# A change to a kernel

A Trainium2 kernel in raw Bass for eight cores. Each change is traced through the code before it is run; then its result is given, and at the end why.

## The inputs

From the reference program:

~~~python
kernel_name = 'mk_decoder_preln_d2_seqx_r8_25a1ff'
~~~

The reference program's inputs, by name, type and shape, before any split over the cores:

~~~text
x: float32 [16, 256, 128]
ctx_1024: float32 [16, 64, 128]
itok_BxSx64_0_2047: int32 [16, 256, 64]
mask_Bx1xSxS2_fk1: float32 [16, 1, 256, 64]
L0_attn_Wkv: float32 [128, 2048]
L0_attn_bkv: float32 [2048]
L0_attn_Wq: float32 [128, 1024]
L0_attn_bq: float32 [1024]
L0_attn_Wp: float32 [1024, 128]
L0_attn_bp: float32 [128]
L0_xattn_W_q: float32 [128, 128]
L0_xattn_W_kv_down: float32 [128, 128]
L0_xattn_W_kv_up: float32 [256, 128]
L0_xattn_W_out: float32 [128, 128]
L0_ffn_ln_scale: float32 [128]
L0_ffn_ln_bias: float32 [128]
L0_ffn_gate_w: float32 [8, 128]
L0_ffn_Wg: float32 [8, 128, 256]
L0_ffn_Wu: float32 [8, 128, 256]
L0_ffn_Wd: float32 [8, 256, 128]
L0_ffn_sWg: float32 [128, 256]
L0_ffn_sWu: float32 [128, 256]
L0_ffn_sWd: float32 [256, 128]
L1_attn_f_in_w: float32 [644, 128]
L1_attn_f_conv_w: float32 [384, 4]
L1_attn_f_conv_b: float32 [384]
L1_attn_f_dt_bias: float32 [4]
L1_attn_f_A_log: float32 [4]
L1_attn_f_Dp: float32 [4]
L1_attn_f_norm_w: float32 [256]
L1_attn_f_out_w: float32 [128, 256]
L1_attn_b_in_w: float32 [644, 128]
L1_attn_b_conv_w: float32 [384, 4]
L1_attn_b_conv_b: float32 [384]
L1_attn_b_dt_bias: float32 [4]
L1_attn_b_A_log: float32 [4]
L1_attn_b_Dp: float32 [4]
L1_attn_b_norm_w: float32 [256]
L1_attn_b_out_w: float32 [128, 256]
L1_xattn_W_q: float32 [128, 1024]
L1_xattn_W_k: float32 [128, 1024]
L1_xattn_W_v: float32 [128, 1024]
L1_xattn_W_o: float32 [1024, 128]
L1_ffn_gate_w: float32 [128, 8]
L1_ffn_gate_b: float32 [8]
L1_ffn_expert_w: float32 [8, 128, 128]
L1_ffn_expert_b: float32 [8, 128]
~~~

## The kernel

This version passes the check below. Parts that the changes do not touch are left out, as marked.

~~~python
from contextlib import ExitStack
import concourse.bass as bass
from concourse import mybir
F32 = mybir.dt.float32
F32R = mybir.dt.float32r
I32 = mybir.dt.int32
BF16 = mybir.dt.bfloat16
ALU = mybir.AluOpType
ACT = mybir.ActivationFunctionType
AX = mybir.AxisListType.X
LN_EXP = "natural_log_exp_and_others"
NCORES = 8
P = 128
BALL, S, D = 16, 256, 128
B = BALL // NCORES
U = S // P
NT = B * U
TOK = NT * P
K = 64
EPS = 1e-5
class Scope:
    def __init__(self, nc, stack, prefix, sems):
        self.nc, self.stack, self.prefix, self.sems = nc, stack, prefix, sems
    def sb(self, name, shape, dt=F32):
        return self.stack.enter_context(self.nc.sbuf_tensor(f"{self.prefix}_{name}", shape, dt))
    def ps(self, name, shape, dt=F32):
        return self.stack.enter_context(self.nc.psum_tensor(f"{self.prefix}_{name}", shape, dt))
    def sem(self, name):
        self.sems.append(self.nc.alloc_semaphore(f"{self.prefix}_{name}"))
        return self.sems[-1]
def bcast(ap, n, where):
    return ap.unsqueeze(where).to_broadcast(list(ap.shape[:where]) + [n] + list(ap.shape[where:]))
def product(pe, out, lhsT, rhs):
# ... lines 34 to 39 stand in the diff
        self.eps = m.sb("eps", [P, 1])
        self.n_counted = self.n_norms = 0
    def set_eps(self, pool):
        pool.memset(self.eps[:, :], EPS).then_inc(self.eps_ready, 1)
class Norm:
    def __init__(self, m, name, n, sems):
        self.n, self.sems = n, sems
        self.stats = m.sb(f"{name}_stats", [P, n, 6])
        self.mv = m.sb(f"{name}_mean_var", [P, n, 2])
        self.ln = m.sb(f"{name}_ln_var", [P, n])
        self.rstd = m.sb(f"{name}_rstd", [P, n])
        self.base = sems.n_counted
        sems.n_counted += 2 * n
        sems.n_norms += 1
        self.nth = sems.n_norms
    def count(self, dve, x, t):
        dve.bn_stats(self.stats[:, t, :], x).then_inc(self.sems.counted, 1)
# ... lines 57 to 60 left out
    def invert(self, act):
        if self.nth == 1:
            act.wait_ge(self.sems.eps_ready, 1)
        act.wait_ge(self.sems.counted, self.base + 2 * self.n)
        act.activation(self.ln[:, :], self.mv[:, :, 1], ACT.Ln, bias=self.sems.eps[:, 0:1]).then_inc(self.sems.inverted, 1)
        act.wait_ge(self.sems.inverted, 2 * self.nth - 1)
        act.activation(self.rstd[:, :], self.ln[:, :], ACT.Exp, scale=-0.5).then_inc(self.sems.inverted, 1)
# ... lines 68 to 71 left out
class Weights:
    def __init__(self, m, dram, groups):
        self.m, self.dram, self.groups = m, dram, groups
        self.loaded = {group: m.sem(f"{group}_loaded") for group in groups}
        self.on_chip = {n: m.sb(f"w_{n}", list(dram[n].shape), dram[n].dtype) for names in groups.values() for n in names}
    def __getitem__(self, name):
        return self.on_chip[name]
    def start(self, sp, group):
        for name in self.groups[group]:
            every = tuple(slice(None) for _ in self.dram[name].shape)
            sp.dma_start(self.on_chip[name][every], self.dram[name]).then_inc(self.loaded[group], 16)
    def wait(self, eng, group):
        eng.wait_ge(self.loaded[group], 16 * len(self.groups[group]))
def row_counter(m, w, bias):
# ... lines 86 to 135 left out
    def unpack(dve):
# ... lines 137 to 148 left out
        dve.tensor_scalar(bias[:, :, :], named, 0.0, NEVER, ALU.is_equal, ALU.mult).then_inc(counted, 1)
# ... lines 150 to 152 left out
    def finish_bias(dve):
        dve.wait_ge(logged, 1)
        dve.wait_ge(counted, 2)
        dve.tensor_tensor(bias[:, :, :], bias[:, :, :], log, ALU.add).then_inc(counted, 1)
        dve.wait_ge(counted, 3)
    return count_rows, unpack, take_logs, finish_bias
def self_attention(nc, block, stack, x, ident, w, sems, own_norm, all_norm, next_norm, bias):
    H, HD = 16, 64
    HP = H // 2
    Q = B * H
    PP = P // BALL
    NALL = S // PP
    NCH = len(all_norm)
    CT = NALL // NCH
    HT = NALL // U
    NTURN = NALL // 4
    NSTEP = HT // 2
    SCALE = 1.0 / HD**0.5
    m = Scope(nc, stack, "sa", sems)
    xall = m.sb("x_all", [P, NALL, D])
    xallT = m.sb("x_all_T", [D, NALL, P])
# ... lines 174 to 179 stand in the diff
    oT = qk[:, :, :, :, :].rearrange("d s b h e -> d (s b h e)").rearrange("d (b h s) -> d b h s", b=B, h=H)
    count_rows, unpack_counts, take_logs, finish_bias = row_counter(m, w, bias)
    with ExitStack() as until_queries:
        early = Scope(nc, until_queries, "sa", sems)
        wqT, wkT = early.sb("wqT", [P, HP, D]), early.sb("wkT", [P, HP, D])
        xnT = early.sb("xnT", [D, 2, NT * P], F32R)
        ah = early.sb("a_halves", [D, 2, 4, 4, D], F32R)
    mh = m.sb("m_heads", [D, 4, 4, D])
    probsT = m.sb("probsT", [P, U, HT, 2 * Q])
    shifted = m.sb("shifted", [P, 2 * HT, BALL])
    probs = m.sb("probs", [P, 2 * HT, BALL])
    rowmax = m.sb("rowmax", [P, 2 * HT])
    rowsum = m.sb("rowsum", [P, 2 * HT])
    rinv = m.sb("rinv", [P, 2 * HT])
    HALVES = 2
    IN = HT // HALVES
    ps_o = m.ps("ps_o", [P, 4, 512])
    ps_s = [m.ps(f"ps_s{u}", [P, 512]) for u in range(2)]
    ps_x = [m.ps(f"ps_x{n}", [P, 512]) for n in range(2)]
    own_ready, own_turned, own_high, own_low = (m.sem(n) for n in ("own_ready", "own_turned", "own_high", "own_low"))
    a_mm, a_high, a_low, qbias_mm, qbias_ready = (m.sem(n) for n in ("a_mm", "a_high", "a_low", "qbias_mm", "qbias_ready"))
    crow_mm, crow_ready, q_mm, q_ready, m_mm, m_ready = (m.sem(n) for n in ("crow_mm", "crow_ready", "q_mm", "q_ready", "m_mm", "m_ready"))
# ... lines 202 to 215 stand in the diff
    def o_view(u, half, k):
        at = P * u + PP * IN * half
        return oT[:, :, :, at : at + PP * IN].rearrange("d b h (i k e) -> d k (b h) i e", k=PP // 2, e=2)[:, k, :, :, :]
    def o_bank(u, half, k):
        return psum_bank[o_banks[u][half][k]].rearrange("d (i e q) -> d q i e", e=2, q=Q)
    OWN_TILES = 5
    def normalise(eng, n, tiles, ready):
        for g in tiles:
            tile = xall[:, CT * n + g, :]
            all_norm[n].tile(eng, tile, tile, g).then_inc(ready, 1)
    @block.sync
# ... lines 227 to 234 stand in the diff
            if name not in ("own", "sa_bq"):
# ... lines 236 to 241 stand in the diff
        for n in range(NCH):
            all_norm[n].ready(pool)
# ... lines 244 to 270 stand in the diff
            if last >= OWN_TILES:
                pe.wait_ge(xn_pool, (CT - OWN_TILES) * n + last + 1 - OWN_TILES)
            if j >= 2:
                pe.wait_ge(xallT_ready, j - 1)
            else:
                pe.wait_ge(qbias_ready, 1)
# ... lines 277 to 309 stand in the diff
                    for e in range(2):
                        s2, i_all = PP // 2 * (HT * u + i) + k, HT * u + i
                        mm = pe.matmul(ps_s[u][Q * k : Q * k + Q, BALL * (2 * i + e) : BALL * (2 * i + e) + BALL],
                                       qk[:, s2, :, :, e].rearrange("d b h -> d (b h)"),
                                       xallT[:, i_all, BALL * (2 * k + e) : BALL * (2 * k + e) + BALL],
# ... lines 315 to 361 stand in the diff
                for k in range(4):
                    rows, i_u = slice(2 * BALL * k, 2 * BALL * k + 2 * BALL), IN * half + i
                    mm = pe.matmul(psum_bank[o_banks[u][half][k]][:, 2 * Q * i : 2 * Q * i + 2 * Q], xall[rows, HT * u + i_u, :],
                                   probsT[rows, u, i_u, :], start=True, stop=True)
# ... lines 366 to 371 stand in the diff
                at_bank, at = place(h)
                mm = pe.matmul(y, oT[:, b, h, P * u : P * u + P], mh[:, at_bank, at, :], start=False, stop=(n == H - 1))
            if b == B - 1:
# ... lines 375 to 380 stand in the diff
        project(0, 1)
        project(1, 0)
        project(1, 1)
    @block.scalar
    def _(act):
        act.preload_act_table_set(LN_EXP)
        own_norm.invert(act)
        act.wait_ge(own_turned, 1)
        act.activation(xnT[:, 0, :], ps_s[1][:, :], ACT.Copy).then_inc(own_high, 1)
# ... lines 390 to 456 stand in the diff
    @block.vector
    def _(dve):
        w.wait(dve, "own")
        for t in range(NT):
            own_norm.count(dve, x[:, t, :], t)
        own_norm.finish(dve)
        own_norm.ready(dve)
        for t in range(NT):
            own_norm.tile(dve, xn[:, t, :], x[:, t, :], t).then_inc(own_ready, 1)
        def statistics(n):
            dve.wait_ge(all_loaded[n], 16)
            for g in range(CT):
                all_norm[n].count(dve, xall[:, CT * n + g, :], g)
            all_norm[n].finish(dve)
        def apply(n):
            all_norm[n].ready(dve)
            normalise(dve, n, range(OWN_TILES), xn_ready)
        def split_a(n):
            dve.wait_ge(a_high, n + 1)
            dve.tensor_tensor(ah[:, 1, n, :, :], ps_o[:, n, :].rearrange("p (c d) -> p c d", d=D), ah[:, 0, n, :, :],
# ... lines 477 to 494 stand in the diff
            if u:
                dve.wait_ge(soft, 6 * u)
# ... lines 497 to 502 stand in the diff
            dve.reciprocal(rinv[:, :], rowsum[:, :]).then_inc(soft, 1)
            dve.wait_ge(soft, 6 * u + 4)
            dve.wait_ge(zeroed, 2)
            if u:
                dve.wait_ge(probsT_ready, u)
            for e in range(2):
                pick = lambda ap: ap.rearrange("p (i e) t -> p i e t", e=2)[:, :, e, :]
                dve.tensor_tensor(spread[:, :, e, e, :], pick(probs[:, :, :]),
                                  pick(bcast(rinv[:, :], BALL, 2)), ALU.mult).then_inc(soft, 1)
            dve.wait_ge(soft, 6 * u + 6)
            dve.transpose(probsT[:, u, :, :].rearrange("p i (e q) -> p i e q", e=2),
                          spread[:, :, :, :, :].rearrange("p i e f t -> p i e (f t)")).then_inc(probsT_ready, 1)
        def add(u):
            dve.wait_ge(projected, u + 1)
            some = slice(B * u, B * u + B)
            dve.tensor_tensor(x[:, some, :], x[:, some, :], psum_bank[y_bank[u]][:, 0 : B * D].rearrange("p (b d) -> p b d", b=B),
# ... lines 519 to 529 left out
class ExpertHalves:
    def __init__(self, keep, w):
        self.raw = [w["ge_wg"], w["ge_wu"]]
        _, self.experts, f = w.dram["ge_wg"].shape
# ... lines 534 to 538 left out
        self.parts = [(n, slice(e, e + 3)) for e in range(0, self.experts, 3) for n in range(2)]
# ... lines 540 to 552 left out
    def copy_high(self, act, i):
        n, some = self.parts[i]
        act.activation(self.halves[n][:, 0, some, :], self.raw[n][:, some, :], ACT.Copy).then_inc(self.high, 1)
    def subtract(self, pool, i):
        n, some = self.parts[i]
        pool.wait_ge(self.high, i + 1)
        pool.tensor_tensor(self.halves[n][:, 1, some, :], self.raw[n][:, some, :], self.halves[n][:, 0, some, :], ALU.subtract).then_inc(self.low, 1)
class CrossContext:
    H, HD = 16, 64
    HP = H // 2
    SCALE = 1.0 / HD**0.5
    def __init__(self, keep, w):
        self.w = w
        self.keyed = keep.sb("keyed", [D, B, self.H, K])
        self.valued = keep.sb("valued", [P, B, self.HP, D])
        self.mask = keep.sb("mask_scaled", [P, NT, K])
    def begin(self, m):
        self.blocks = {n: m.sb(f"{n}_blocks", [P, B, self.HP, 2, K]) for n in ("key", "value")}
# ... lines 571 to 580 left out
    def project(self, pe, which):
# ... lines 582 to 586 left out
        for c in range(self.HP):
# ... lines 588 to 591 left out
    def copy_blocks(self, act, which, half):
        act.wait_ge(self.zeroed, 2)
        act.wait_ge(self.project_mm, (2 if which == "value" else 0) + half + 1)
        for e in range(2):
            rows = slice(K * e, K * e + K)
            src = self.banks[half][rows, :].rearrange("p (c b k) -> p c b k", c=4, b=B)
            act.activation(self.blocks[which][rows, :, 4 * half : 4 * half + 4, e, :].rearrange("p b c k -> p c b k"), src,
                           ACT.Copy).then_inc(self.block_ready, 1)
    def fold(self, pe, j):
# ... lines 601 to 608 left out
        else:
            b, half = (j - 4) // 2, (j - 4) % 2
            for i in range(4):
                c = 4 * half + i
# ... lines 613 to 615 left out
    def copy_folded(self, act, j):
        act.wait_ge(self.fold_mm, j + 1)
        bank = self.banks[j % 2]
        if j < 4:
            op = act.activation(self.keyed[:, :, 4 * j : 4 * j + 4, :].rearrange("p b (c e) k -> p c b (e k)", c=2),
                                bank[:, :].rearrange("p (c b k) -> p c b k", c=2, b=B), ACT.Copy, scale=self.SCALE)
        else:
            b, half = (j - 4) // 2, (j - 4) % 2
            op = act.activation(self.valued[:, b, 4 * half : 4 * half + 4, :], bank[:, :].rearrange("p (c d) -> p c d", d=D), ACT.Copy)
        op.then_inc(self.folded, 1)
def gathered_attention(nc, block, stack, x, ident, w, sems, norm, next_norm, bias, halves, cross):
    H, HD = 16, 8
    HP, VW = H // 2, 2 * (HD + 1)
    SCALE = 1.0 / HD**0.5
    HK = H * K
# ... lines 631 to 633 left out
    keys = m.sb("keys", [P, B, H, K])
    vals = m.sb("vals", [P, B, HP, VW])
    xn = m.sb("xn", [P, B, U, D])
    xnT = m.sb("xnT", [P, B, U * P])
    qT = m.sb("qT", [P, B, U * P])
    logits = m.sb("logits", [P, 2, H, K])
    rowmax = m.sb("rowmax", [P, 2, H])
    shifted = m.sb("shifted", [P, 2, H, K])
    probs = m.sb("probs", [P, 2, HK])
    probsT = m.sb("probsT", [P, 2, HP, P])
    rinv = m.sb("rinv", [P, 2, HP, 2])
    o = m.sb("o", [P, U, D])
    oT = m.sb("oT", [P, U, P])
    ps_s = m.ps("ps_s", [P, H, K])
    ps_p = m.ps("ps_p", [P, HP, P])
    ps_m = m.ps("ps_m", [P, 512])
    ps_o = m.ps("ps_o", [P, 512])
# ... lines 651 to 653 left out
    ps_q = [ps_m[:, 0 : U * P], ps_o[:, 0 : U * P]]
    ctx_mm, ctx_ready, key_mm, key_ready = (m.sem(n) for n in ("ctx_mm", "ctx_ready", "key_mm", "key_ready"))
    val_mm, val_ready, keys_ready, ones_ready = (m.sem(n) for n in ("val_mm", "val_ready", "keys_ready", "ones_ready"))
    xn_ready, xn_turned, xnT_ready, q_mm, qT_ready = (m.sem(n) for n in ("xn_ready", "xn_turned", "xnT_ready", "q_mm", "qT_ready"))
    scored, logits_ready, max_ready, shifted_ready = (m.sem(n) for n in ("scored", "logits_ready", "max_ready", "shifted_ready"))
# ... lines 659 to 663 left out
    def _(pool):
        w.wait(pool, "ga")
        w.wait(pool, "ge")
        for h2 in range(2):
            col = vals[:, :, :, h2 * (HD + 1) + HD].rearrange("p b c -> p (b c)")
            pool.tensor_copy(col, bcast(pmask[:, h2], B * HP, 1)).then_inc(ones_ready, 1)
        cross.zero(pool)
        pool.wait_ge(key_ready, 1)
        for b in range(B):
            pool.tensor_tensor(keys[:, b, :, :], bcast(kT[:, b, :], H, 1), bcast(hmask[:, :], K, 2), ALU.mult).then_inc(keys_ready, 1)
# ... lines 674 to 677 left out
    def _(pe):
# ... lines 679 to 686 left out
        halves.gate_bias(pe, ps_o)
        def turn_x(b):
            pe.wait_ge(xn_ready, U * b + U)
            if b:
                pe.wait_ge(xnT_ready, b)
            for u in range(U):
                mm = pe.transpose(ps_p[:, 4 * b + u, :], xn[:, b, u, :], ident[:, :])
            mm.then_inc(xn_turned, 1)
        def queries(b):
            pe.wait_ge(xnT_ready, b + 1)
            if b:
                pe.wait_ge(halves.gbias_ready, 1)
            pe.matmul(ps_q[b], w["ga_qT"][:, :], xnT[:, b, :], start=True, stop=True).then_inc(q_mm, 1)
        def scores(n):
            b, u = n // U, n % U
            if n:
                pe.wait_ge(logits_ready, n)
            else:
                pe.wait_ge(val_ready, 1)
                pe.wait_ge(ones_ready, 2)
            if u == 0:
                pe.wait_ge(qT_ready, b + 1)
                pe.wait_ge(keys_ready, b + 1)
            for half in range(2):
                mm = pe.matmul(ps_s[:, 8 * half : 8 * half + 8, :], qT[:, b, P * u : P * u + P], keys[:, b, 8 * half : 8 * half + 8, :],
                               start=True, stop=True)
            mm.then_inc(scored, 1)
        def turn_probs(n):
# ... lines 715 to 717 left out
            for c in range(HP):
                mm = pe.transpose(ps_p[:, c, :], probs[:, n % 2, P * c : P * c + P], ident[:, :])
                if c % 4 == 3:
                    mm.then_inc(probs_turned, 1)
        def attend(n):
# ... lines 723 to 725 left out
            for c in range(HP):
                mm = pe.matmul(ps_o[:, VW * c : VW * c + VW], probsT[:, n % 2, c, :], vals[:, n // U, c, :], start=True, stop=True)
            mm.then_inc(attended, 1)
        def turn_o(b):
            pe.wait_ge(o_ready, U * b + U)
            if b:
                pe.wait_ge(x_out, b)
            for u in range(U):
                mm = pe.transpose(ps_m[:, P * u : P * u + P], o[:, u, :], ident[:, :])
            mm.then_inc(o_turned, 1)
        def project(b):
            pe.wait_ge(oT_ready, b + 1)
            for u in range(U):
                mm = pe.matmul(ps_m[:, 256 + P * u : 256 + P * u + P], oT[:, u, :], w["ga_outT"][:, :], start=True, stop=True)
            mm.then_inc(projected, 1)
        for b in range(B):
            turn_x(b)
            queries(b)
        scores(0)
        cross.project(pe, "value")
        scores(1)
        cross.fold(pe, 0)
        turn_probs(0)
        scores(2)
# ... lines 750 to 752 left out
        scores(3)
# ... lines 754 to 769 left out
    def _(act):
        act.wait_ge(ctx_mm, 1)
        for e in range(2):
            act.activation(cT[:, :, e, :], ps_m[:, 0 : B * K].rearrange("p (b k) -> p b k", b=B), ACT.Copy).then_inc(ctx_ready, 1)
        act.wait_ge(key_mm, 1)
        act.activation(kT[:, :, :], ps_s[:, 0:B, :], ACT.Copy).then_inc(key_ready, 1)
        norm.invert(act)
        w.wait(act, "ge")
        halves.copy_high(act, 0)
        for b in range(B):
            act.wait_ge(xn_turned, b + 1)
            act.activation(xnT[:, b, :].rearrange("p (u q) -> p u q", u=U), ps_p[:, 4 * b : 4 * b + U, :], ACT.Copy).then_inc(xnT_ready, 1)
            act.wait_ge(q_mm, b + 1)
            act.activation(qT[:, b, :], ps_q[b], ACT.Copy, scale=SCALE).then_inc(qT_ready, 1)
        for half in range(2):
            cross.copy_blocks(act, "key", half)
        halves.copy_high(act, 1)
        for half in range(2):
            cross.copy_blocks(act, "value", half)
        def exp(n):
# ... lines 790 to 792 left out
            act.activation(probs[:, n % 2, :], shifted[:, n % 2, :, :].rearrange("p h k -> p (h k)"), ACT.Exp).then_inc(exp_ready, 1)
        def copy_probs(n):
            if n >= 2:
                act.wait_ge(attended, n - 1)
            for half in range(2):
                act.wait_ge(probs_turned, 2 * n + half + 1)
                act.activation(probsT[:, n % 2, 4 * half : 4 * half + 4, :], ps_p[:, 4 * half : 4 * half + 4, :], ACT.Copy).then_inc(probsT_ready, 1)
        def copy_o(b):
            act.wait_ge(o_turned, b + 1)
            act.activation(oT[:, :, :], ps_m[:, 0:256].rearrange("p (u q) -> p u q", u=U), ACT.Copy).then_inc(oT_ready, 1)
# ... lines 803 to 816 left out
        copy_o(0)
# ... lines 818 to 822 left out
        copy_o(1)
        cross.copy_folded(act, 7)
    @block.vector
    def _(dve):
# ... lines 827 to 830 left out
        for b in range(B):
            for u in range(U):
                norm.tile(dve, xn[:, b, u, :], x[:, B * u + b, :], B * u + b).then_inc(xn_ready, 1)
        halves.copy_gate_bias(dve, ps_o)
        dve.wait_ge(val_mm, 1)
        dst = vals[:, :, :, :].rearrange("p b c (e w) -> p (b c) e w", e=2)[:, :, :, 0:HD]
        src = ps_v.rearrange("p b (c e d) -> p (b c) e d", e=2, d=HD)
        dve.tensor_tensor(dst, src, bcast(bcast(pmask[:, :], HD, 2), B * HP, 1), ALU.mult).then_inc(val_ready, 1)
        def shift(n):
            b, u = n // U, n % U
            dve.wait_ge(scored, n + 1)
# ... lines 842 to 844 left out
            dve.tensor_tensor(logits[:, n % 2, :, :], ps_s[:, :, :], bcast(bias[:, B * u + b, :], H, 1), ALU.add).then_inc(logits_ready, 1)
            dve.wait_ge(logits_ready, n + 1)
            dve.tensor_reduce(rowmax[:, n % 2, :], logits[:, n % 2, :, :], AX, ALU.max).then_inc(max_ready, 1)
            dve.wait_ge(max_ready, n + 1)
            dve.tensor_tensor(shifted[:, n % 2, :, :], logits[:, n % 2, :, :], bcast(rowmax[:, n % 2, :], K, 2),
                              ALU.subtract).then_inc(shifted_ready, 1)
        def divide(n):
            u = n % U
            dve.wait_ge(attended, n + 1)
            if n >= U:
                dve.wait_ge(o_turned, n // U)
            out = ps_o[:, 0 : HP * VW].rearrange("p (c e w) -> p c e w", c=HP, e=2)
            dve.reciprocal(rinv[:, n % 2, :, :], out[:, :, :, HD]).then_inc(rinv_ready, 1)
            dve.wait_ge(rinv_ready, n + 1)
            dve.tensor_tensor(o[:, u, :].rearrange("p (c e d) -> p c e d", c=HP, e=2), out[:, :, :, 0:HD],
                              bcast(rinv[:, n % 2, :, :], HD, 3), ALU.mult).then_inc(o_ready, 1)
        def add(b):
            dve.wait_ge(projected, b + 1)
            view = x[:, :, :].rearrange("p (u b) d -> p u b d", u=U)[:, :, b, :]
            dve.tensor_tensor(view, view, ps_m[:, 256:512].rearrange("p (u d) -> p u d", u=U), ALU.add).then_inc(x_out, 1)
            dve.wait_ge(x_out, b + 1)
            for u in range(U):
# ... lines 867 to 877 left out
def gated_experts(nc, block, stack, x, ident, w, sems, norm, next_norm, halves):
# ... lines 879 to 887 left out
    xnT = m.sb("xnT", [D, TOK])
# ... lines 889 to 897 left out
    xn_ready, xn_turned = m.sem("xn_ready"), m.sem("xn_turned")
# ... lines 899 to 902 left out
    def _(pe):
# ... lines 904 to 906 left out
        mm.then_inc(xn_turned, 1)
        pe.wait_ge(xnT_ready, 1)
        for t in range(NT):
            mm = pe.matmul(ps_l[:, E * t : E * t + E], xnT[:, P * t : P * t + P], gateS[:, :], start=True, stop=True)
        mm.then_inc(logits_mm, 1)
        pe.wait_ge(xT_low, 1)
        def up(e, c):
# ... lines 914 to 916 left out
            for raw, bank in zip((wgs, wus), ps_u[c]):
                product(pe, bank[:, :], lambda half: raw[:, half, e, P * c : P * c + P], lambda half: xT[:, half, :]).then_inc(up_mm, 1)
# ... lines 919 to 934 left out
    def _(act):
        norm.invert(act)
# ... lines 937 to 940 left out
        act.wait_ge(xn_turned, 1)
        act.activation(xnT[:, :], ps_u[0][0][:, :], ACT.Copy).then_inc(xnT_ready, 1)
        act.activation(xT[:, 0, :], ps_u[0][0][:, :], ACT.Copy).then_inc(xT_high, 1)
# ... lines 944 to 953 left out
    def _(dve):
# ... lines 955 to 965 left out
        dve.tensor_tensor(xT[:, 1, :], xnT[:, :], xT[:, 0, :], ALU.subtract).then_inc(xT_low, 1)
# ... lines 967 to 1042 left out
INNER, STATE, TAPS, HEADS = 256, 64, 4, 4
HEADDIM = INNER // HEADS
CONV = INNER + 2 * STATE
def state_space(nc, block, stack, x, ident, w, sems, norm, next_norm):
# ... lines 1047 to 1053 left out
    xnT = m.sb("xnT", [D, TOK])
    pad = m.sb("padded", [P, DIRS, CH, B, S + TAPS - 1])
    acc = m.sb("convolved", [P, DIRS, CH, B, S])
    xs = m.sb("xs", [P, DIRS, CH, B, S])
# ... lines 1058 to 1060 left out
    sc = m.sb("scores", [P, DIRS, NT, P])
# ... lines 1062 to 1083 left out
    padded, xn_ready, xn_turned, xnT_ready = (m.sem(n) for n in ("padded", "xn_ready", "xn_turned", "xnT_ready"))
# ... lines 1085 to 1098 left out
    hole = lambda d: S if d else 0
# ... lines 1100 to 1104 left out
    def tile(v, q):
        d, b = v // B, v % B
        return d, U * b + (1 - q if d else q)
    @block.gpsimd
    def _(pool):
# ... lines 1110 to 1134 left out
    def _(pe):
# ... lines 1136 to 1139 left out
        mm.then_inc(xn_turned, 1)
        pe.wait_ge(xnT_ready, 1)
        def project(d):
            win = w[f"{dirs[d]}_in"]
            for c in range(CH):
# ... lines 1145 to 1147 left out
                pe.matmul(ps_in[c][:, :], win[:, INNER + P * c : INNER + P * c + P], xnT[:, :], start=True, stop=True).then_inc(in_mm, 1)
            for g in range(NT):
                if d and g % 2 == 0:
                    pe.wait_ge(z_ready, 2 * (d - 1) + g // 2 + 1)
                mm = pe.matmul(ps_z[g // 2][:, INNER * (g % 2) : INNER * (g % 2) + INNER], xnT[:, P * g : P * g + P], win[:, 0:INNER], start=True, stop=True)
                if g % 2:
                    mm.then_inc(z_mm, 1)
        def project_dt():
            for g in range(NT):
                mm = pe.matmul(ps_dt[:, DIRS * HEADS * g : DIRS * HEADS * (g + 1)], xnT[:, P * g : P * g + P], w["ss_dt_in"][:, :], start=True, stop=True)
# ... lines 1158 to 1267 left out
    def _(act):
        norm.invert(act)
        act.wait_ge(xn_turned, 1)
        act.activation(xnT[:, :], banks[7][:, :], ACT.Copy).then_inc(xnT_ready, 1)
# ... lines 1272 to 1276 left out
        act.activation(small[:, 4, :, :, :], small[:, 3, :, :, :], ACT.Ln, bias=1.0).then_inc(a_sem, 1)
        act.preload_act_table(ACT.Silu)
        act.wait_ge(padded, DIRS)
        def copy_projections(d):
            for c in range(CH):
                act.wait_ge(in_mm, CH * d + c + 1)
                act.activation(pad[:, d, c, :, first(d) : first(d) + S], ps_in[c][:, :].rearrange("p (b s) -> p b s", b=B), ACT.Copy).then_inc(in_ready, 1)
                act.activation(acc[:, d, c, :, :], ps_in[c][:, :].rearrange("p (b s) -> p b s", b=B), ACT.Identity,
                               scale=conv_w(d)[:, c, TAPS - 1 : TAPS], bias=conv_b(d)[:, c : c + 1]).then_inc(own_tap, 1)
# ... lines 1286 to 1291 left out
        def copy_c(d):
            act.wait_ge(c_mm, d + 1)
            act.activation(cs[:, d, :], ps_c[:, :], ACT.Copy).then_inc(c_ready, 1)
        def copy_turned(d, g):
            act.wait_ge(turned_in, NT * d + g + 1)
            act.activation(xb[:, d, g, :], ps_turned[d][g % 2][:, 0 : INNER + STATE], ACT.Copy).then_inc(xb_ready, 1)
# ... lines 1298 to 1319 left out
        def copy_state(v):
# ... lines 1321 to 1323 left out
            act.activation(st[:, :], ps_s[0:STATE, 0:INNER], ACT.Copy).then_inc(state_ready, 1)
        def square(v, q):
# ... lines 1326 to 1332 left out
            act.activation(yT[:, q, :, :], ps_t[q][:, 0:INNER].rearrange("p (c j) -> p c j", c=2), ACT.Copy).then_inc(yT_ready, 1)
        def copy_out(v, q):
            d, g = tile(v, q)
            act.wait_ge(out_mm, 2 * v + q + 1)
            act.activation(y_out[:, d, g, :], ps_t[q][:, INNER : INNER + D], ACT.Copy).then_inc(out_ready, 1)
# ... lines 1338 to 1364 left out
    def _(dve):
# ... lines 1366 to 1371 left out
        def convolve(d):
            for c in range(CH):
                dve.wait_ge(in_ready, CH * d + c + 1)
                dve.wait_ge(own_tap, CH * d + c + 1)
                for n in range(TAPS - 1):
                    at = TAPS - 1 - n if d else n
# ... lines 1378 to 1477 left out
class ThresholdExperts:
# ... lines 1479 to 1481 left out
    def __init__(self, m, x, ident, w, norms, small, large):
# ... lines 1483 to 1487 left out
        self.xnT = m.sb("te_xnT", [D, NT, P])
# ... lines 1489 to 1493 left out
        self.xn_ready, self.xn_turned, self.xnT_ready = (m.sem(f"te_{n}") for n in ("xn_ready", "xn_turned", "xnT_ready"))
# ... lines 1495 to 1499 left out
    def some(self, g):
        return slice(self.G * g, self.G * g + self.G)
    def store(self, sp, out_dram, stored):
        for t in range(NT):
            sp.wait_ge(self.x_out, t + 1)
            sp.dma_start(out_dram[:, t, :], self.x[:, t, :]).then_inc(stored, 16)
        sp.wait_ge(stored, 16 * NT)
    def turn(self, pe, g):
# ... lines 1508 to 1510 left out
        mm.then_inc(self.xn_turned, 1)
# ... lines 1512 to 1532 left out
    def invert(self, act, g):
        self.norms[g].invert(act)
    def copy_turned(self, act, g):
        act.wait_ge(self.xn_turned, g + 1)
        act.activation(self.xnT[:, self.some(g), :], self.ps_t[g][:, 0 : self.G * P].rearrange("p (t q) -> p t q", q=P), ACT.Copy).then_inc(self.xnT_ready, 1)
    def exp(self, act, g):
        act.wait_ge(self.gated, self.STEPS * g + 3)
        act.activation(self.gt[:, 2, self.some(g), :], self.gt[:, 1, self.some(g), :], ACT.Exp).then_inc(self.gate_exp, 1)
    def copy_weights(self, act, g):
        act.wait_ge(self.turned, g + 1)
        act.activation(self.wT[:, self.some(g), :], self.ps_l[g][0 : self.E, P : P + self.G * P].rearrange("p (t q) -> p t q", q=P), ACT.Copy).then_inc(self.wT_ready, 1)
    def statistics(self, dve, g):
        self.norms[g].finish(dve)
# ... lines 1546 to 1549 left out
    def gate(self, dve, g):
# ... lines 1551 to 1575 left out
        dve.tensor_tensor(self.weight[:, self.some(g), :], gt(4), bcast(gs(5), E, 2), ALU.mult).then_inc(gated, 1)
# ... lines 1577 to 1598 left out
def cross_attention(nc, block, stack, x, ident, w, sems, norm, next_norms, cross, out_dram, stored):
    H, HP = cross.H, cross.HP
    m = Scope(nc, stack, "xa", sems)
    xn = m.sb("xn", [P, NT, D])
    xnT = m.sb("xnT", [D, NT, P])
    rowmax = m.sb("rowmax", [P, 2, H])
    shifted = m.sb("shifted", [P, 2, H, K])
    probs = m.sb("probs", [P, 2, H, K])
    rowsum = m.sb("rowsum", [P, 2, H])
    rinv = m.sb("rinv", [P, 2, H])
    normed = m.sb("normed", [P, 2, H * K])
    probsT = m.sb("probsT", [P, HP, P])
# ... lines 1611 to 1614 left out
    xn_ready, xn_turned, xnT_ready = (m.sem(n) for n in ("xn_ready", "xn_turned", "xnT_ready"))
    scored, max_ready, shifted_ready = (m.sem(n) for n in ("scored", "max_ready", "shifted_ready"))
# ... lines 1617 to 1630 left out
    def _(pool):
# ... lines 1632 to 1634 left out
    def _(pe):
# ... lines 1636 to 1640 left out
        def scores(n):
            for half in range(2):
                mm = pe.matmul(ps_s[n % 2][:, 8 * half : 8 * half + 8, :], xnT[:, n, :], cross.keyed[:, n % B, 8 * half : 8 * half + 8, :],
                               start=False, stop=True)
            mm.then_inc(scored, 1)
# ... lines 1646 to 1665 left out
        mm.then_inc(xn_turned, 1)
# ... lines 1667 to 1689 left out
    def _(act):
        norm.invert(act)
        act.wait_ge(xn_turned, 1)
        act.activation(xnT[:, :, :], ps_y[0][:, :].rearrange("p (t q) -> p t q", t=NT), ACT.Copy).then_inc(xnT_ready, 1)
        def exp(n):
# ... lines 1695 to 1697 left out
            act.activation(probs[:, n % 2, :, :], shifted[:, n % 2, :, :], ACT.Exp).then_inc(exp_ready, 1)
        def copy_probs(n):
            if n:
                act.wait_ge(attended, n)
            for half in range(2):
                act.wait_ge(probs_turned, 2 * n + half + 1)
                act.activation(probsT[:, 4 * half : 4 * half + 4, :], ps_a[half], ACT.Copy).then_inc(probsT_ready, 1)
# ... lines 1705 to 1720 left out
    def _(dve):
# ... lines 1722 to 1725 left out
        def shift(n):
            i = n % 2
            dve.wait_ge(scored, n + 1)
            if n >= 2:
                dve.wait_ge(exp_ready, n - 1)
            dve.tensor_reduce(rowmax[:, i, :], ps_s[i][:, :, :], AX, ALU.max).then_inc(max_ready, 1)
            dve.wait_ge(max_ready, n + 1)
            dve.tensor_tensor(shifted[:, i, :, :], ps_s[i][:, :, :], bcast(rowmax[:, i, :], K, 2), ALU.subtract).then_inc(shifted_ready, 1)
        def invert(n):
            i = n % 2
            dve.wait_ge(exp_ready, n + 1)
            if n >= 2:
                dve.wait_ge(rinv_ready, n - 1)
                dve.wait_ge(normed_ready, n - 1)
            dve.tensor_reduce(rowsum[:, i, :], probs[:, i, :, :], AX, ALU.add).then_inc(summed, 1)
            dve.wait_ge(summed, n + 1)
            dve.reciprocal(rinv[:, i, :], rowsum[:, i, :]).then_inc(rinv_ready, 1)
# ... lines 1743 to 1773 left out
    def _(sp):
# ... lines 1775 to 1787 left out
def decoder(nc, dram, out_dram):
    sems = []
    with ExitStack() as stack:
# ... lines 1791 to 1796 left out
        all_norm = [Norm(m, f"all{n}", S * BALL // P // 4, norm_sems) for n in range(4)]
# ... lines 1798 to 1808 left out
        bias = m.sb("row_bias", [P, NT, K])
# ... lines 1810 to 1820 left out
def kernel(**inp):
# ... lines 1822 to 1878 left out
    dram = {n: nc.dram_tensor(f"in_{n}", v.shape, mybir.dt.from_np(v.dtype), kind="ExternalInput").ap() for n, v in maps[0].items()}
# ... lines 1880 to 1884 left out
~~~

## The check

Each version is built for the chip and then run in the instruction-level simulator with its race detector on. The run must end, and the outputs must be finite and agree with the reference within bounds. A version can fail by a data race, a semaphore race, a deadlock, NaN or inf, wrong values, a read of memory that it has not written, or a refusal by the build. The simulator fills memory that was never written with NaN and refuses most reads of bytes that still belong to an earlier tile.

## Change 1, to the kernel above

~~~diff
--- before.py
+++ after.py
@@ -34,6 +34,9 @@
     for n, (a, b) in enumerate(((0, 1), (1, 0), (0, 0))):
         mm = pe.matmul(out, lhsT(a), rhs(b), start=(n == 0), stop=(n == 2))
     return mm
+def keep_busy(pe, out, operand, n):
+    for _ in range(n):
+        pe.matmul(out, operand, operand, start=True, stop=True)
 class NormSems:
     def __init__(self, m):
         self.counted, self.inverted, self.eps_ready = m.sem("counted"), m.sem("inverted"), m.sem("eps_ready")
@@ -174,6 +177,7 @@
     xn = m.sb("xn", [P, NT, D])
     qbias = m.sb("q_bias", [D, H])
     one = m.sb("one", [1, P])
+    idle = m.sb("idle_operand", [P, P])
     crow = m.sb("const_row", [1, D])
     qk = m.sb("queries", [D, S // 2, B, H, 2])
     spread = m.sb("spread", [P, HT, 2, 2, BALL])
@@ -202,14 +206,18 @@
     xn_ready, xn_pool, xn_turned, xallT_ready, zeroed = (m.sem(n) for n in ("xn_ready", "xn_pool", "xn_turned", "xallT_ready", "zeroed"))
     scored, soft, exp_ready, probsT_ready = (m.sem(n) for n in ("scored", "soft", "exp_ready", "probsT_ready"))
     attended, o_copied, projected, x_out = (m.sem(n) for n in ("attended", "o_copied", "projected", "x_out"))
-    qk_loaded = m.sem("qk_loaded")
+    qk_loaded, idle_ready, xallT_late = m.sem("qk_loaded"), m.sem("idle_ready"), m.sem("xallT_late")
     all_loaded = [m.sem(f"x_all_loaded{n}") for n in range(NCH)]
     psum_bank = [ps_o[:, n, :] for n in range(4)] + [ps_s[0][:, :], ps_s[1][:, :], ps_x[0][:, :], ps_x[1][:, :]]
     o_banks = [[(0, 1, 2, 3), (6, 7, 4, 0)], [(2, 3, 4, 5), (6, 7, 0, 2)]]
     y_bank = [1, 3]
-    q_banks = [[4, 5, 4, 5] + [0, 1, 4, 5] * 3, [0, 1, 5, 2] * 4]
+    Q_BANKS = ((4, 5, 0, 1), (0, 1, 2))
+    M_BANKS = (3, 5)
+    CROW_BANK = 3
     def q_bank(u, n):
-        return psum_bank[q_banks[u][n]]
+        return psum_bank[Q_BANKS[u][n % len(Q_BANKS[u])]]
+    def m_bank(n):
+        return psum_bank[M_BANKS[n % 2]]
     def place(h):
         return 2 * (h // 2 // 4) + h % 2, h // 2 % 4
     heads = sorted(range(H), key=place)
@@ -227,8 +235,9 @@
     def _(sp):
         w.start(sp, "own")
         w.start(sp, "sa_bq")
-        sp.dma_start(wqT[:, :, :], w.dram["sa_wqT"]).then_inc(qk_loaded, 16)
-        sp.dma_start(wkT[:, :, :], w.dram["sa_wkT"]).then_inc(qk_loaded, 16)
+        for half in (slice(0, HP // 2), slice(HP // 2, HP)):
+            sp.dma_start(wqT[:, half, :], w.dram["sa_wqT"][:, half, :]).then_inc(qk_loaded, 16)
+            sp.dma_start(wkT[:, half, :], w.dram["sa_wkT"][:, half, :]).then_inc(qk_loaded, 16)
         for n in range(NCH):
             sp.dma_start(xall[:, CT * n : CT * n + CT, :], w.dram["x_all"][:, CT * n : CT * n + CT, :]).then_inc(all_loaded[n], 16)
         for name in w.groups:
@@ -236,6 +245,7 @@
                 w.start(sp, name)
     @block.gpsimd
     def _(pool):
+        pool.memset(idle[:, :], 0.0).then_inc(idle_ready, 1)
         own_norm.sems.set_eps(pool)
         pool.memset(one[:, :], 1.0).then_inc(zeroed, 1)
         pool.memset(spread[:, :, :, :, :], 0.0).then_inc(zeroed, 1)
@@ -244,27 +254,31 @@
             normalise(pool, n, range(OWN_TILES, CT), xn_pool)
     @block.tensor
     def _(pe):
+        pe.wait_ge(idle_ready, 1)
+        keep_busy(pe, ps_x[1][:, 0:P], idle[:, :], 14)
         w.wait(pe, "own")
         pe.wait_ge(own_ready, NT)
         for t in range(NT):
             mm = pe.transpose(ps_s[1][:, P * t : P * t + P], xn[:, t, :], ident[:, :])
         mm.then_inc(own_turned, 1)
+        keep_busy(pe, ps_x[1][:, 0:P], idle[:, :], 4)
         w.wait(pe, "sa_bq")
         bq = w["sa_bq"]
-        pe.wait_ge(qk_loaded, 32)
         def fold_queries(n):
             for h in heads[4 * n : 4 * n + 4]:
                 r, c = HD * (h % 2), h // 2
                 bank, at = place(h)
                 mm = pe.matmul(ps_o[:, bank, P * at : P * at + P], wqT[r : r + HD, c, :], wkT[r : r + HD, c, :], start=True, stop=True)
             mm.then_inc(a_mm, 1)
+        pe.wait_ge(qk_loaded, 32)
         fold_queries(0)
         fold_queries(1)
+        pe.wait_ge(qk_loaded, 64)
+        fold_queries(2)
+        fold_queries(3)
         for c in range(HP):
             mm = pe.matmul(ps_x[0][:, 2 * c : 2 * c + 2], wkT[:, c, :], bq[:, c, :], start=True, stop=True)
         mm.then_inc(qbias_mm, 1)
-        fold_queries(2)
-        fold_queries(3)
         def turn(j):
             n, last = 4 * j // CT, (4 * j + 3) % CT
             pe.wait_ge(xn_ready, OWN_TILES * n + min(OWN_TILES, last + 1))
@@ -277,33 +291,41 @@
             for g in range(4):
                 mm = pe.transpose(ps_x[j % 2][:, P * g : P * g + P], xall[:, 4 * j + g, :], ident[:, :])
             mm.then_inc(xn_turned, 1)
-        def queries(u, n):
-            at_bank, at = place(heads[n])
-            pe.wait_ge(a_low, 4 if u else max(at_bank + 1, 2 if n >= 4 else 1))
-            if u:
-                pe.wait_ge(q_ready, H + n - 3 if n >= 4 else H)
-            elif n >= 2:
-                pe.wait_ge(q_ready, n - 1 if n < 8 else n - 3)
-            product(pe, q_bank(u, n)[:, 0 : B * P], lambda half: ah[:, half, at_bank, at, :],
-                    lambda half: xnT[:, half, B * P * u : B * P * u + B * P]).then_inc(q_mm, 1)
+        def queries(u, some):
+            for n in some:
+                at_bank, at = place(heads[n])
+                back = len(Q_BANKS[u])
+                pe.wait_ge(a_low, at_bank + 1 if u == 0 else 4)
+                if u == 0 and n in (2, 3):
+                    pe.wait_ge(a_low, n - 1)
+                elif n >= back:
+                    pe.wait_ge(q_ready, H * u + n - back + 1)
+                elif u:
+                    pe.wait_ge(q_ready, H)
+                product(pe, q_bank(u, n)[:, 0 : B * P], lambda half: ah[:, half, at_bank, at, :],
+                        lambda half: xnT[:, half, B * P * u : B * P * u + B * P]).then_inc(q_mm, 1)
         wvT, wp, bv, bp = w["sa_wvT"], w["sa_wp"], w["sa_bv"], w["sa_bp"]
         def fold_values(n):
             if n == 0:
                 w.wait(pe, "sa_vp")
+                pe.wait_ge(a_low, 4)
+            if n == 1:
+                pe.wait_ge(q_ready, H)
             if n >= 2:
                 pe.wait_ge(m_ready, n - 1)
             for i in range(4 * n, 4 * n + 4):
                 h = heads[i]
                 r, c = HD * (h % 2), h // 2
                 at_bank, at = place(h)
-                mm = pe.matmul(ps_o[:, 3 * (n % 2), P * at : P * at + P], wvT[r : r + HD, c, :], wp[r : r + HD, c, :], start=True, stop=True)
+                mm = pe.matmul(m_bank(n)[:, P * at : P * at + P], wvT[r : r + HD, c, :], wp[r : r + HD, c, :], start=True, stop=True)
             mm.then_inc(m_mm, 1)
         def fold_bias():
             pe.wait_ge(zeroed, 1)
-            pe.wait_ge(xallT_ready, NTURN)
+            pe.wait_ge(o_copied, 4)
+            row = psum_bank[CROW_BANK][0:1, 0:D]
             for c in range(HP):
-                pe.matmul(ps_x[0][0:1, 0:D], bv[:, c : c + 1], wp[:, c, :], start=(c == 0), stop=False)
-            pe.matmul(ps_x[0][0:1, 0:D], one[:, 0:1], bp[:, :], start=False, stop=True).then_inc(crow_mm, 1)
+                pe.matmul(row, bv[:, c : c + 1], wp[:, c, :], start=(c == 0), stop=False)
+            pe.matmul(row, one[:, 0:1], bp[:, :], start=False, stop=True).then_inc(crow_mm, 1)
         def scores(u, some):
             for i in some:
                 for k in range(4):
@@ -315,47 +337,41 @@
                                        start=True, stop=True, skip_group_check=True)
             return mm
         pe.wait_ge(own_low, 1)
-        for n in range(8):
-            queries(0, n)
+        queries(0, range(8))
         turn(0)
         turn(1)
-        for n in range(8, H):
-            queries(0, n)
+        queries(0, range(8, H))
         turn(2)
         turn(3)
-        for n in range(4):
-            queries(1, n)
-        pe.wait_ge(xallT_ready, 2)
-        for n in range(4, 8):
-            queries(1, n)
-            scores(0, [2 * n - 8, 2 * n - 7])
+        queries(1, range(3))
+        fold_values(0)
+        fold_values(1)
+        pe.wait_ge(xallT_ready, 4)
+        scores(0, range(4))
+        for n in range(3):
+            queries(1, [3 + n])
+            mm = scores(0, range(4 * n + 4, 4 * n + 8))
+        mm.then_inc(scored, 1)
         turn(4)
         turn(5)
-        pe.wait_ge(xallT_ready, 4)
-        for n in range(8, H):
-            queries(1, n)
-            mm = scores(0, [n])
-        mm.then_inc(scored, 1)
+        queries(1, range(6, 8))
+        fold_values(2)
+        queries(1, range(8, 10))
         turn(6)
         turn(7)
+        fold_values(3)
+        queries(1, range(10, H))
         pe.wait_ge(q_ready, U * H)
-        fold_values(0)
-        pe.wait_ge(xallT_ready, 6)
-        scores(1, range(4))
-        fold_values(1)
-        scores(1, range(4, 8))
-        fold_values(2)
-        pe.wait_ge(xallT_ready, NTURN)
-        scores(1, range(8, 12))
-        fold_values(3)
-        scores(1, range(12, HT)).then_inc(scored, 1)
-        fold_bias()
+        pe.wait_ge(m_ready, 4)
+        pe.wait_ge(xallT_ready, NTURN - 2)
+        pe.wait_ge(xallT_late, 2)
+        scores(1, range(HT)).then_inc(scored, 1)
         def attend(u, half):
             if half == 0:
                 pe.wait_ge(probsT_ready, u + 1)
-                if u == 0:
-                    pe.wait_ge(m_ready, 4)
+                if u:
                     pe.wait_ge(crow_ready, 1)
+                    pe.wait_ge(o_copied, 7)
             else:
                 pe.wait_ge(o_copied, 8 * u + 1)
             for i in range(IN):
@@ -366,6 +382,7 @@
             mm.then_inc(attended, 1)
         def project(u, b):
             pe.wait_ge(o_copied, 2 * 4 * (u + 1))
+            pe.wait_ge(crow_ready, 1)
             y = psum_bank[y_bank[u]][:, D * b : D * b + D]
             pe.matmul(y, one[:, :], crow[:, :], start=True, stop=False)
             for n, h in enumerate(heads):
@@ -375,6 +392,7 @@
                 mm.then_inc(projected, 1)
         attend(0, 0)
         attend(0, 1)
+        fold_bias()
         project(0, 0)
         attend(1, 0)
         attend(1, 1)
@@ -390,67 +408,53 @@
         def copy_a(n):
             act.wait_ge(a_mm, n + 1)
             act.activation(ah[:, 0, n, :, :], ps_o[:, n, :].rearrange("p (c d) -> p c d", d=D), ACT.Copy).then_inc(a_high, 1)
-        copy_a(0)
-        copy_a(1)
+        for n in range(4):
+            copy_a(n)
+        all_norm[0].invert(act)
         act.wait_ge(qbias_mm, 1)
         act.activation(qbias[:, :], ps_x[0][:, 0:H], ACT.Copy).then_inc(qbias_ready, 1)
-        copy_a(2)
-        copy_a(3)
         act.wait_ge(qbias_ready, 1)
-        all_norm[0].invert(act)
-        def copy_queries(u, n):
-            h = heads[n]
-            act.wait_ge(q_mm, H * u + n + 1)
-            act.activation(qk[:, S // 4 * u : S // 4 * u + S // 4, :, h, :].rearrange("d s b e -> d b s e"),
-                           q_bank(u, n)[:, 0 : B * P].rearrange("d (b s e) -> d b s e", b=B, e=2),
-                           ACT.Identity, bias=qbias[:, h : h + 1]).then_inc(q_ready, 1)
+        def copy_queries(u, some):
+            for n in some:
+                h = heads[n]
+                act.wait_ge(q_mm, H * u + n + 1)
+                act.activation(qk[:, S // 4 * u : S // 4 * u + S // 4, :, h, :].rearrange("d s b e -> d b s e"),
+                               q_bank(u, n)[:, 0 : B * P].rearrange("d (b s e) -> d b s e", b=B, e=2),
+                               ACT.Identity, bias=qbias[:, h : h + 1]).then_inc(q_ready, 1)
         def copy_turned(j):
             act.wait_ge(xn_turned, j + 1)
             act.activation(xallT[:, 4 * j : 4 * j + 4, :], ps_x[j % 2][:, :].rearrange("p (i t) -> p i t", t=P),
                            ACT.Copy).then_inc(xallT_ready, 1)
-        def copy_values(n):
-            act.wait_ge(m_mm, n + 1)
-            act.activation(mh[:, n, :, :], ps_o[:, 3 * (n % 2), :].rearrange("p (c d) -> p c d", d=D), ACT.Copy).then_inc(m_ready, 1)
         def soften(u):
             act.wait_ge(soft, 6 * u + 2)
             act.activation(probs[:, :, :], shifted[:, :, :], ACT.Exp, scale=SCALE).then_inc(exp_ready, 1)
-        for n in range(8):
-            copy_queries(0, n)
+        copy_queries(0, range(6))
+        all_norm[1].invert(act)
+        copy_queries(0, range(6, 8))
         copy_turned(0)
         copy_turned(1)
-        for n in range(8, 12):
-            copy_queries(0, n)
-        all_norm[1].invert(act)
-        for n in range(12, H):
-            copy_queries(0, n)
+        copy_queries(0, range(8, 10))
+        all_norm[2].invert(act)
+        copy_queries(0, range(10, 15))
+        all_norm[3].invert(act)
+        copy_queries(0, range(15, H))
         copy_turned(2)
         copy_turned(3)
-        for n in range(4):
-            copy_queries(1, n)
-        all_norm[2].invert(act)
-        for n in range(4, 8):
-            copy_queries(1, n)
+        copy_queries(1, range(6))
         copy_turned(4)
         copy_turned(5)
-        for n in range(8, 12):
-            copy_queries(1, n)
-        all_norm[3].invert(act)
-        for n in range(12, H):
-            copy_queries(1, n)
-        copy_turned(6)
-        copy_turned(7)
+        copy_queries(1, range(6, 8))
         soften(0)
-        for n in range(4):
-            copy_values(n)
-        act.wait_ge(crow_mm, 1)
-        act.activation(crow[:, :], ps_x[0][0:1, 0:D], ACT.Copy).then_inc(crow_ready, 1)
+        copy_queries(1, range(8, H))
         def copy_o(u, half):
             act.wait_ge(attended, 2 * u + half + 1)
             for k in range(4):
                 act.activation(o_view(u, half, k), o_bank(u, half, k), ACT.Copy).then_inc(o_copied, 1)
+        copy_o(0, 0)
         soften(1)
-        copy_o(0, 0)
         copy_o(0, 1)
+        act.wait_ge(crow_mm, 1)
+        act.activation(crow[:, :], psum_bank[CROW_BANK][0:1, 0:D], ACT.Copy).then_inc(crow_ready, 1)
         copy_o(1, 0)
         copy_o(1, 1)
         take_logs(act)
@@ -477,18 +481,28 @@
                               ALU.subtract).then_inc(a_low, 1)
         dve.wait_ge(own_high, 1)
         dve.tensor_tensor(xnT[:, 1, :], ps_s[1][:, :], xnT[:, 0, :], ALU.subtract).then_inc(own_low, 1)
-        statistics(0)
+        def copy_values(n):
+            dve.wait_ge(m_mm, n + 1)
+            dve.tensor_copy(mh[:, n, :, :], m_bank(n).rearrange("p (c d) -> p c d", d=D)).then_inc(m_ready, 1)
+        def copy_turned(j):
+            dve.wait_ge(xn_turned, j + 1)
+            dve.tensor_copy(xallT[:, 4 * j : 4 * j + 4, :], ps_x[j % 2][:, :].rearrange("p (i t) -> p i t", t=P)).then_inc(xallT_late, 1)
         split_a(0)
         split_a(1)
+        statistics(0)
+        split_a(2)
+        split_a(3)
         apply(0)
         statistics(1)
-        split_a(2)
-        split_a(3)
+        statistics(2)
         apply(1)
-        statistics(2)
+        statistics(3)
         apply(2)
-        statistics(3)
+        copy_values(0)
+        copy_values(1)
         apply(3)
+        copy_turned(NTURN - 2)
+        copy_turned(NTURN - 1)
         def softmax(u):
             dve.wait_ge(scored, u + 1)
             logits = ps_s[u][:, :].rearrange("p (g t) -> p g t", t=BALL)
@@ -497,6 +511,9 @@
             dve.tensor_reduce(rowmax[:, :], logits, AX, ALU.max).then_inc(soft, 1)
             dve.wait_ge(soft, 6 * u + 1)
             dve.tensor_tensor(shifted[:, :, :], logits, bcast(rowmax[:, :], BALL, 2), ALU.subtract).then_inc(soft, 1)
+            if u == 0:
+                copy_values(2)
+                copy_values(3)
             dve.wait_ge(exp_ready, u + 1)
             dve.tensor_reduce(rowsum[:, :], probs[:, :, :], AX, ALU.add).then_inc(soft, 1)
             dve.wait_ge(soft, 6 * u + 3)
~~~

### Trace

1. The diff, hunk by hunk.
   - `keep_busy` is new: plain matmuls with no increment. `idle` [P, P] is new.
   - New semaphores are `idle_ready` and `xallT_late`.
   - `q_banks` becomes `Q_BANKS` ((4,5,0,1) and (0,1,2)). `M_BANKS` is (3,5) and `CROW_BANK` is 3.
   - SP splits the wqT and wkT loads into halves: four DMAs on `qk_loaded`.
   - Pool zeroes `idle`.
   - PE waits `qk_loaded` 32, then 64. Queries, value folds, scores and turns are reordered, `scored` moves earlier, and `fold_bias` moves after attend(0,1).
   - ACT drops copy_values and copy_turned(6,7), and `soften(0)` moves before queries(1,8..15).
   - DVE takes copy_values and the last two turned copies.

   Constants: H=16, HT=16, NCH=4, CT=8, NTURN=8, Q=32. PSUM banks: 0-3 are ps_o, 4-5 are ps_s, 6-7 are ps_x.

2. keep_busy. `pe.wait_ge(idle_ready, 1)` follows the Pool memset of the whole tile, so the operand is written. Output goes to bank 7, which nobody reads until turn(1) overwrites it with start flags. Both are PE writes, and the skill's TensorE page states that matmuls start and complete in program order. Closed.

3. Split weight loads. SP issues wqT[0:4], wkT[0:4], wqT[4:8], wkT[4:8] back to back, each `.then_inc(qk_loaded, 16)`, with no wait between. PE does `pe.wait_ge(qk_loaded, 32)` and then `fold_queries(0)`. place(h) gives heads 0,2,4,6 and then 1,3,5,7 for n=0,1, so c is 0..3: exactly the first halves. Does 32 mean those two have landed? Four DMAs can bring 64. The skill's DMA page says that completion is not FIFO per issuing queue, that each participating engine adds its own +1, and that with DMAs in flight on one semaphore an intermediate threshold can be met by the later DMA's early completions. For example, 10 from each of the first two and 6 from each of the last two make 32 while data is missing. The old code waited for 32 out of 32, the full total. The new 32 can be met by different increments. No other wait stands between SP's issue and the first `fold_queries` that would prove the halves landed. This is a semaphore race. The wait for 64 is the full total and is sound.

4. queries(0,·) banks. n=0,1 use banks 4,5; bank 5's own turned data has been read, by `own_low`. n=2 goes to bank 0 and waits a_low 1; n=3 goes to bank 1 and waits a_low 2. n=4 waits q_ready 1 for bank 4; n=15 waits q_ready 12. All are drained before reuse.

5. queries(1,·) banks. n=0..2 use banks 0,1,2 with q_ready 16 and a_low 4. n=3 waits 17, n=9 waits 23, n=15 waits 29, each the copy of three trips earlier. Sound.

6. Value folds. fold(0) uses bank 3 after a_low 4. fold(1) uses bank 5 after q_ready 16. fold(2) waits m_ready 1 and fold(3) waits m_ready 2. scores(1) reuses bank 5 after m_ready 4. The DVE copies are PSUM to SBUF in fp32, which is legal.

7. Is there a cycle? ACT runs copies (1,0..5), turned 4 and 5, copies 6 and 7, then soften(0), which waits soft 2. DVE reaches that after apply(3), copy_turned(6) and copy_turned(7), so it needs xn_turned 8. PE before turn(7) needs queries(1,9), i.e. q_ready 23; ACT has given 24 before soften. turn(7) needs xallT_ready 6, also given. copy_values(3) needs fold_values(3), which stands before queries(1,10). No cycle.

8. Attend banks. attend(0,0) writes 0-3 after q_ready 32 and m_ready 4. attend(0,1) writes 6,7,4,0; xallT_late 2 covers 6 and 7, probsT_ready covers 4, and o_copied 1 covers 0. fold_bias takes bank 3 at o_copied 4. attend(1,0) takes 2,3,4,5 with crow_ready 1 and o_copied 7. attend(1,1) waits 9 for bank 2. Sound.

9. SBUF reuse. `until_queries` closes after `wqT`, `wkT`, `xnT`, `ah`, and then `mh`, `probsT`, `shifted`, `probs` are allocated. If freed space is taken again from its start, offsets in bytes per partition are:
   - wqT 0-4096, wkT -8192, xnT -12288, ah -28672, with ah high banks 0..3 at 12288, 14336, 16384, 18432.
   - mh 0-8192, probsT -16384, shifted 16384-18432, probs 18432-20480.

   So `shifted` lies on ah's high bank 2, and `probs` on high bank 3.

10. Formerly `scored` 1 came after queries(1,15), and so did every write to `shifted`. Now it comes after queries(1,5). DVE writes `shifted` after turn(7), while queries(1,10) and (1,11) still read bank 2. ACT writes `probs` in soften(0). Is that ordered before or after queries(1,12)? Query 12 waits q_ready 16+12-3+1=26, and ACT gives 25 and 26 only after soften. Hence query 12 reads overwritten bank 3 data. The write to probsT[:,0] at 8192-12288 likewise meets xnT with no wait against the last queries. This is a second fault, a data race or wrong values, given that placement; the allocator's exact placement is not printed, though the scope's name and nesting point to it.

11. mh written early by DVE covers wqT and wkT; their last readers, fold_queries(3) and the qbias matmuls, precede fold_values on PE. That part closes.

12. Weighing. Two faults stand. The wait for 32 on `qk_loaded` is met first in program order, needs no assumption on placement, and is a threshold that four unordered DMAs can reach. The early softmax over `ah` and `xnT` comes later and would show as a data race. The forecast is a failure, with the semaphore race reported first and the data race next in likelihood.

Verdict before the run: it fails with a semaphore race (chance of passing: 4 in 100).

### Result

The version failed with a semaphore race.

~~~text
SemaphoreRace: PE (I-161) waits for semaphore $144 sa_qk_loaded >= 32, which can be met by SP (I-55) (incremented it to 16), SP (I-56) (incremented it to 32) and also by SP (I-57) (incremented it to 48), SP (I-58) (incremented it to 64): on hardware the wait may pass after either.
~~~

## Trying a fix

Step 3 already found this fault: `qk_loaded >= 32` is meant to count I-55 and I-56, the first halves, while I-57 and I-58, the second halves, can fill the same count. Each half needs its own semaphore, waited to its full 32. Steps 9 and 10 name a second slip, mended too.

~~~diff
--- before.py
+++ after.py
@@ -184,4 +184,9 @@
     oT = qk[:, :, :, :, :].rearrange("d s b h e -> d (s b h e)").rearrange("d (b h s) -> d b h s", b=B, h=H)
     count_rows, unpack_counts, take_logs, finish_bias = row_counter(m, w, bias)
+    shifted = m.sb("shifted", [P, 2 * HT, BALL])
+    probs = m.sb("probs", [P, 2 * HT, BALL])
+    rowmax = m.sb("rowmax", [P, 2 * HT])
+    rowsum = m.sb("rowsum", [P, 2 * HT])
+    rinv = m.sb("rinv", [P, 2 * HT])
     with ExitStack() as until_queries:
         early = Scope(nc, until_queries, "sa", sems)
@@ -191,9 +196,4 @@
     mh = m.sb("m_heads", [D, 4, 4, D])
     probsT = m.sb("probsT", [P, U, HT, 2 * Q])
-    shifted = m.sb("shifted", [P, 2 * HT, BALL])
-    probs = m.sb("probs", [P, 2 * HT, BALL])
-    rowmax = m.sb("rowmax", [P, 2 * HT])
-    rowsum = m.sb("rowsum", [P, 2 * HT])
-    rinv = m.sb("rinv", [P, 2 * HT])
     HALVES = 2
     IN = HT // HALVES
@@ -207,5 +207,6 @@
     scored, soft, exp_ready, probsT_ready = (m.sem(n) for n in ("scored", "soft", "exp_ready", "probsT_ready"))
     attended, o_copied, projected, x_out = (m.sem(n) for n in ("attended", "o_copied", "projected", "x_out"))
-    qk_loaded, idle_ready, xallT_late = m.sem("qk_loaded"), m.sem("idle_ready"), m.sem("xallT_late")
+    qk_loaded = [m.sem(f"qk_loaded{n}") for n in range(2)]
+    idle_ready, xallT_late = m.sem("idle_ready"), m.sem("xallT_late")
     all_loaded = [m.sem(f"x_all_loaded{n}") for n in range(NCH)]
     psum_bank = [ps_o[:, n, :] for n in range(4)] + [ps_s[0][:, :], ps_s[1][:, :], ps_x[0][:, :], ps_x[1][:, :]]
@@ -236,7 +237,7 @@
         w.start(sp, "own")
         w.start(sp, "sa_bq")
-        for half in (slice(0, HP // 2), slice(HP // 2, HP)):
-            sp.dma_start(wqT[:, half, :], w.dram["sa_wqT"][:, half, :]).then_inc(qk_loaded, 16)
-            sp.dma_start(wkT[:, half, :], w.dram["sa_wkT"][:, half, :]).then_inc(qk_loaded, 16)
+        for n, half in enumerate((slice(0, HP // 2), slice(HP // 2, HP))):
+            sp.dma_start(wqT[:, half, :], w.dram["sa_wqT"][:, half, :]).then_inc(qk_loaded[n], 16)
+            sp.dma_start(wkT[:, half, :], w.dram["sa_wkT"][:, half, :]).then_inc(qk_loaded[n], 16)
         for n in range(NCH):
             sp.dma_start(xall[:, CT * n : CT * n + CT, :], w.dram["x_all"][:, CT * n : CT * n + CT, :]).then_inc(all_loaded[n], 16)
@@ -271,8 +272,8 @@
                 mm = pe.matmul(ps_o[:, bank, P * at : P * at + P], wqT[r : r + HD, c, :], wkT[r : r + HD, c, :], start=True, stop=True)
             mm.then_inc(a_mm, 1)
-        pe.wait_ge(qk_loaded, 32)
+        pe.wait_ge(qk_loaded[0], 32)
         fold_queries(0)
         fold_queries(1)
-        pe.wait_ge(qk_loaded, 64)
+        pe.wait_ge(qk_loaded[1], 32)
         fold_queries(2)
         fold_queries(3)
@@ -528,4 +529,5 @@
                                   pick(bcast(rinv[:, :], BALL, 2)), ALU.mult).then_inc(soft, 1)
             dve.wait_ge(soft, 6 * u + 6)
+            dve.wait_ge(q_mm, U * H)
             dve.transpose(probsT[:, u, :, :].rearrange("p i (e q) -> p i e q", e=2),
                           spread[:, :, :, :, :].rearrange("p i e f t -> p i e (f t)")).then_inc(probsT_ready, 1)
~~~

Each half's wait now equals its semaphore's full total. `shifted`, `probs` and the row tensors no longer share bytes with `ah`, and `probsT` is written only after all 32 queries. Those queries need ACT's copies, which follow `soften(0)` but not the transpose, so no cycle forms. The risks are 4480 more bytes per partition at the peak of `self_attention`, one more semaphore, and a hazard in lines left out. A pass is likely. Chance of passing: 83 in 100.

The patched version passed the check.

The run confirms that the patched version passes in the simulator; it was not run on a chip. Separate full totals cure the fault. The moved buffers and the `q_mm` wait were never tested alone: the "second slip" rests on assumed placement, so they may be unneeded. They give up reuse of 4480 bytes and any overlap of the first transpose with the last queries. Of ACT's second-set copies, only those from `range(8, H)` follow `soften(0)`.

## Why change 1 failed

The deciding rule is on the DMA page of the Trainium skill: completion is not FIFO per issuing engine, and each SDMA engine that a transfer uses adds its own share. Before the change two DMAs were waited for at 32, their full total, which protected the same matmuls.

A chip can be harmed: `fold_queries(0)` could read stale weights. That page reports stale reads measured on trn2 when DMAs in flight shared a semaphore. This kernel was not run on one.

The trace in hindsight. The forecast was right, and step 3 decided it.

Steps 9 and 10 rest on a guess about placement, that `probsT`, `shifted` and `probs` take over the space of `xnT` and `ah`. The offsets recount correctly under it: `shifted` at 16384, `probs` at 18432. The first run stopped at the semaphore race, so it does not show this second fault. The patched version takes `shifted` and `probs` out of that space and makes the write of `probsT` wait for all the queries, so its pass neither confirms nor refutes the suspicion.

That pass supports steps 4 to 8 in the simulator, since the order of the work on PE, ACT and DVE is kept and one DVE wait is added. For step 11, `mh` is still allocated after the early scope closes and DVE still writes it early; the pass agrees with that step but does not show where `mh` was placed.

To carry over. When a load is split into several DMAs on one semaphore, check that every wait equals the total of all increments that may have arrived by then. A partial threshold proves no particular transfer, so each group waited for separately needs its own semaphore, unless the later group's increments are ordered after the wait or after the increments that the wait counts.
